# A change to a kernel

A Trainium2 kernel in Tile for eight cores. Each change is traced through the code before it is run; then its result is given, and at the end why.

## The inputs

From the reference program:

~~~python
kernel_name = 'mk_conv_preact_d2_conv_nchw16_9132c0'
~~~

The reference program's inputs, by name, type and shape, before any split over the cores:

~~~text
x: bfloat16 [4, 16, 256, 256]
L0_conv_conv_w: bfloat16 [400, 16, 3, 3]
L0_conv_conv_b: bfloat16 [400]
L1_conv_base_weight: bfloat16 [16, 16, 9, 9]
L1_conv_spline_weight: bfloat16 [16, 16, 9, 9, 8]
L1_conv_spline_scaler: bfloat16 [16, 16, 9, 9]
L1_conv_bias_weight: bfloat16 [16]
~~~

## The kernel

This version passes the check below. Parts that the changes do not touch are left out, as marked.

~~~python
import ml_dtypes
import numpy as np
import concourse.bass as bass
from concourse import libnrt, mybir
BF = mybir.dt.bfloat16
F16 = mybir.dt.float16
F32 = mybir.dt.float32
ALU = mybir.AluOpType
ACT = mybir.ActivationFunctionType
AX = mybir.AxisListType
RING = [0, 1, 2, 3, 5, 6, 7, 8]
U_GROUPS = [
    [(6, 1, 3), (11, 2, 2), (16, 1, 3)],
    [(0, 1, 5), (5, 5, 3)],
    [(20, 1, 5), (9, 5, 3)],
]
PITCH = 260
WROWS = 136
G8 = [list(range(8))]
SEL = 1.0 / 256.0
SHIFT = 60.0
SCALE = float(np.exp(-SHIFT)) * SEL
LIMIT = 140.0
PL = 66 * 256
PLANE = WROWS * PITCH
TW = 488
def input_shard_spec():
    return {"x": (("core_a", "core_b"), None, None, None)}
# ... lines 29 to 38 left out
    mats = np.concatenate([a1, a1j, a2], axis=1).astype(np.float32)
# ... lines 40 to 46 left out
    tab = np.zeros((8, 128, TW), np.float32)
# ... lines 48 to 88 left out
def kernel(tc, ins, outs):
# ... lines 90 to 93 left out
    sc, bias = ins["L1_conv_spline_scaler"], ins["L1_conv_bias_weight"]
# ... lines 95 to 99 left out
    xwh = nc.dram_tensor("x_halo", [16, 2, 5 * PITCH], BF)
    xjd = nc.dram_tensor("x_rows", [2, 16, 64, 256], BF)
    xw = nc.dram_tensor("xw_pad", [16, WROWS, PITCH], BF)
    x1d = nc.dram_tensor("x1_rows", [2, 16, 66, 256], BF)
    wspl_d = nc.dram_tensor("w_spline", [2, 4, 16, 144], F16)
    wbase_d = nc.dram_tensor("w_base", [16, 144], F16)
    gath = nc.dram_tensor("gath_rows", [4, 16, 256, 256], BF)
    pid = nc.sync.partition_id()
    h128 = (pid % 2) * 128
    ctx = tc.sbuf_pool(name="const", bufs=1)
    const = ctx.__enter__()
    tab = const.tile([128, TW], F32, name="tab")
    mats = tab[:, 104:488]
    sel = const.tile([128, 2, 32], BF, name="sel")
    bias_p = const.tile([128, 1], F32, name="bias_p")
    bias_b = const.tile([128, 1], BF, name="bias_b")
    w1 = const.tile([128, 384], BF, name="w1")
    w2 = const.tile([128, 128], BF, name="w2")
    xj = const.tile([128, 8, 2, 256], BF, name="xj")
    xc = const.tile([128, 8, 2, 256], BF, name="xc")
    xh = const.tile([32, 256], BF, name="xh")
    xch = const.tile([32, 256], BF, name="xch")
    xct2 = const.tile([128, 2, 16, PITCH], BF, name="xct2")
    xcts = [xct2[:, i] for i in range(2)]
    x1h = const.tile([32, 256], BF, name="x1h")
    st2 = const.tile([128, 8, 6], F32, name="st2")
    wt = const.tile([128, 2, 4, 3, 32], F16, name="wt")
    ws = const.tile([128, 3, 32], F16, name="ws")
    eps1 = const.tile([128, 1], F32, name="eps1")
    okf = const.tile([128, 1], BF, name="okf")
    w1u = const.tile([128, 384], BF, name="w1u")
    w2u = const.tile([128, 128], BF, name="w2u")
    oneb = const.tile([128, 128], BF, name="oneb")
    cnt_i = const.tile([1, 1], mybir.dt.int32, name="cnt_i")
    nc.vector.memset(oneb[:], 1.0)
    warm = const.tile([128, 1], F32, name="warm")
# ... lines 136 to 138 left out
    ev = const.tile([128, 8, 2], F32, name="ev")
    coll = tc.collective(replica_groups=G8, shared_outs=[gath[:, :, :, :], ev[:]], sems=len(sgroups) + 1)
    cc = coll.__enter__()
    order = tc.manual_schedule(engines={mybir.EngineType.PE, mybir.EngineType.Pool, mybir.EngineType.SP, mybir.EngineType.DVE})
    order.__enter__()
    with tc.sbuf_pool(name="init", bufs=1) as ini, tc.psum_pool(name="psi", bufs=1) as psi:
        swt = ini.tile([128, 2, 9, 72], BF, name="swt")
        sct = ini.tile([128, 2, 9, 9], BF, name="sct")
        bwt = ini.tile([128, 2, 9, 9], BF, name="bwt")
        prod = ini.tile([128, 18, 9, 8], F32, name="prod")
        acc = ini.tile([128, 2, 72], F32, name="acc")
        bac = ini.tile([128, 2, 9], F32, name="bac")
        dif = ini.tile([128, 18, 4], F32, name="dif")
        lh = ini.tile([128, 2, 4, 18], F16, name="lh")
        bh = ini.tile([128, 18], F16, name="bh")
        wv_ = ini.tile([128, 2, 16, 9], F16, name="wv_")
        wb_ = ini.tile([128, 16, 9], F16, name="wb_")
        wsf = ini.tile([128, 3, 2, 16], F32, name="wsf")
        mk2 = ini.tile([128, 3, 16], F32, name="mk2")
        cs = ini.tile([128, 2], F32, name="cs")
        guard = ini.tile([128, 532], BF, name="guard")
        xo = ini.tile([128, 16, 256], BF, name="xo")
        xt_ = ini.tile([128, 16, 256], BF, name="xt_")
        ab = ini.tile([128, 4096], BF, name="ab")
        hl = ini.tile([32, 5, 256], BF, name="hl")
        ahl = ini.tile([32, 1280], BF, name="ahl")
        aw1 = ini.tile([128, 384], F32, name="aw1")
        aw2 = ini.tile([128, 128], F32, name="aw2")
        st = ini.tile([128, 12, 6], F32, name="st")
        s12 = ini.tile([128, 2], F32, name="s12")
        mxs = ini.tile([128, 2], F32, name="mxs")
        r8 = ini.tile([128, 10], BF, name="r8")
        mv = ini.tile([128, 2], F32, name="mv")
        gs = ini.tile([128, 2, 2], F32, name="gs")
        va = ini.tile([128, 2], F32, name="va")
        sd = ini.tile([128, 2], F32, name="sd")
        rs = ini.tile([128, 2], F32, name="rs")
        nb = ini.tile([128, 2], F32, name="nb")
        hs = ini.tile([32, 2], F32, name="hs")
        vb = ini.tile([128, 2], F32, name="vb")
        nba = ini.tile([128, 1], F32, name="nba")
        vb2 = ini.tile([128, 3], F32, name="vb2")
        bs = ini.tile([128, 3], F32, name="bs")
        bm = ini.tile([128, 1], F32, name="bm")
        flag = ini.tile([128, 1], F32, name="flag")
        xn = ini.tile([128, 16, PITCH], BF, name="xn")
        hn = ini.tile([32, 5, PITCH], BF, name="hn")
        hm = ini.tile([32, 4, PITCH], BF, name="hm")
        wn = ini.tile([100, 4, 144], BF, name="wn")
        wr = ini.tile([100, 4, 145], BF, name="wr")
        bn = ini.tile([100, 4, 1], BF, name="bn")
        perm = ini.tile([100, 4, 384], BF, name="perm")
        junk = ini.tile([128, 2048], BF, name="junk")
# ... lines 192 to 201 left out
        for r in range(2):
            src = x[0, :, bass.ds(h128, 128), :]
            src = bass.AP(src.tensor, src.offset + r * 256, [[65536, 16], [512, 64], [1, 256]])
            nc.sync.dma_start(xjd[r, :, :, :], src)
        for j in range(4):
            nc.sync.dma_start(xj[32 * j:32 * j + 32, :, :, :].rearrange("p g q w -> p (g q) w"), bass.AP(xjd, j * 256, [[16384, 32], [1024, 16], [1, 256]]))
# ... lines 208 to 229 left out
        pw1 = psi.tile([128, 384], F32, name="pw1")
        pw2 = psi.tile([128, 128], F32, name="pw2")
# ... lines 232 to 236 left out
        nc.scalar.copy(w1u[:], pw1[:])
        for t in range(3):
            nc.scalar.copy(w2u[32 * t:32 * t + 17, :], pw2[32 * t:32 * t + 17, :])
        nc.scalar.activation(aw1[:], pw1[:], ACT.Abs)
        for t in range(3):
            nc.scalar.activation(aw2[32 * t:32 * t + 17, :], pw2[32 * t:32 * t + 17, :], ACT.Abs)
# ... lines 243 to 251 left out
        wd_ = 4096
# ... lines 253 to 257 left out
        pv_ = psi.tile([128, 2, 10], F32, name="pv_")
        for i in range(2):
            nc.tensor.matmul(pv_[:, i, 0:8], lhsT=guard[:, 128 * i:128 * i + 128], rhs=r8[:, 0:8], start=True, stop=True)
        nc.vector.bn_aggr(mv[:], st[:].rearrange("p a b -> p (a b)"))
        nc.vector.scalar_tensor_tensor(mv[:, 1:2], mv[:, 0:1], mv[:, 0:1], mv[:, 1:2], ALU.mult, ALU.add)
        nc.vector.scalar_tensor_tensor(mv[:], mv[:], 0.75, s12[:], ALU.mult, ALU.add)
        pm = psi.tile([128, 2, 2], F32, name="pm")
        nc.tensor.matmul(pm[:, 0, :], lhsT=mats[:, 0:128], rhs=mv[:], start=True, stop=True)
        nc.tensor.matmul(pm[:, 1, :], lhsT=mats[:, 128:256], rhs=mv[:], start=True, stop=True)
        nc.vector.tensor_copy(gs[:], pm[:])
        nc.vector.tensor_mul(va[:], gs[:, :, 0], gs[:, :, 0])
        nc.vector.tensor_sub(va[:], gs[:, :, 1], va[:])
        nc.scalar.activation(sd[:], va[:], ACT.Sqrt, bias=eps1[:])
        nc.scalar.activation(ahl[:], hl[:].rearrange("p r w -> p (r w)"), ACT.Abs)
        nc.vector.reciprocal(rs[:], sd[:])
        nc.vector.scalar_tensor_tensor(nb[:], gs[:, :, 0], -1.0, rs[:], ALU.mult, ALU.mult)
        nc.vector.tensor_scalar(xn[:, :, 2:258], xo[:], rs[:, 0:1], nb[:, 0:1], ALU.mult, ALU.add)
        nc.sync.dma_start(xw[:, 4:132, :].rearrange("c (s r) w -> c s (r w)", s=8), xn[:].rearrange("p r w -> p (r w)"))
        nc.vector.tensor_mul(hs[:, 0:1], rs[0:32, 1:2], tab[0:32, 16:17])
        nc.vector.tensor_mul(hs[:, 1:2], nb[0:32, 1:2], tab[0:32, 16:17])
        nc.vector.tensor_scalar(hm[:, :, 2:258], hl[:, 1:5, :], hs[:, 0:1], hs[:, 1:2], ALU.mult, ALU.add)
        nc.vector.tensor_scalar(hn[:, :, 2:258], hl[:], rs[0:32, 1:2], nb[0:32, 1:2], ALU.mult, ALU.add)
        for s_ in range(2):
            nc.sync.dma_start(
                bass.AP(xw, (2 if s_ == 0 else 132) * PITCH, [[WROWS * PITCH, 16], [1, (2 + s_) * PITCH]]),
                hm[16 * s_:16 * s_ + 16, s_:2 * s_ + 2, :].rearrange("p r w -> p (r w)"))
        nc.scalar.dma_start(xwh[:, :, :].rearrange("c s m -> s c m"), hn[:].rearrange("p r w -> p (r w)"))
# ... lines 285 to 294 left out
        bd = psi.tile([128, 8], F32, name="bd")
# ... lines 296 to 319 left out
        pv = prod[:].rearrange("p (o k) n s -> p o k (n s)", o=2)
# ... lines 321 to 351 left out
    tctx = tc.sbuf_pool(name="t23", bufs=1, reuse_waits="tile")
    tp = tctx.__enter__()
    ynt = tp.tile([128, 4, 512], F32, name="ynt")
    ynx = [[ynt[:, 2 * i + k] for k in range(2)] for i in range(2)]
    fcount = [0]
    x1 = tp.tile([128, 8, 2, 256], BF, name="x1")
    t2 = tp.tile([128, 2, 33, 256], BF, name="t2")
    t3 = tp.tile([128, 32, 256], BF, name="t3")
    def load_t2(hf, par, k0, n, eng=None):
        q = 64 * hf
        o = (32 * hf + k0) * 256 + (16 * PL if par == 0 else 256)
        (eng or nc.sync).dma_start(t2[q:q + 64, par, k0:k0 + n, :].rearrange("p r w -> p (r w)"), bass.AP(x1d, o, [[0, 4], [PL, 16], [1, n * 256]]))
    def load_t3(hf, p0, n):
        for i in range(2):
            q = 64 * hf + 32 * i
            o = (32 * hf + p0) * 256 + (256 if i else 16 * PL)
            nc.sync.dma_start(t3[q:q + 32, p0:p0 + n, :].rearrange("p r w -> p (r w)"), bass.AP(x1d, o, [[256, 2], [PL, 16], [1, n * 256]]))
    with (
        tc.sbuf_pool(name="s1", bufs=2, reuse_waits="tile") as s1,
        tc.sbuf_pool(name="s1e", bufs=7, reuse_waits="tile") as s1e,
        tc.psum_pool(name="pl", bufs=2, reuse_waits="tile") as pl,
        tc.psum_pool(name="pr", bufs=1, reuse_waits="tile") as pr,
    ):
        def offsets(t):
            res = []
            for (u0, us, n) in U_GROUPS[t]:
                dy, dx = u0 // 5 - 2, u0 % 5 - 2
                step = 1 if us == 1 else (2 if us == 2 else PITCH)
                res.append((dy, dx, step, n))
            return res
        def k1_(lg, rp, first, w=w1):
            for t in range(3):
                nc.tensor.matmul(lg[:, t, :], lhsT=w[:, 128 * t:128 * t + 128], rhs=rp, start=first, stop=not first)
        def k2_(lg, rx, first, w=w2, n=18):
            for t in range(3):
                nc.tensor.matmul(lg[:, t, :], lhsT=w[32 * t:32 * t + n, :], rhs=rx[32 * t:32 * t + n], start=first, stop=not first)
        def post(lg, px, share=False):
            e = s1e.tile([128, 3, 512], BF, name="e")
            ex = s1e.tile([128, 3, 512], BF, name="ex")
            nc.scalar.activation(e[:], lg[:], ACT.Exp)
            exv = ex[:].rearrange("p t (r w) -> p t r w", w=256)
            ev = e[:].rearrange("p t (r w) -> p t r w", w=256)
            if share:
                nc.gpsimd.tensor_mul(exv[:, 2], ev[:, 2], px[:, 2])
                nc.vector.tensor_mul(exv[:, 0:2], ev[:, 0:2], px[:, 0:2])
            else:
                nc.vector.tensor_mul(exv, ev, px)
            return e, ex
        def finish_a(num, den, np_, n, xcv):
            y, nx = ynx[fcount[0] % 2]
            fcount[0] += 1
            nc.vector.tensor_scalar(y[:np_, :n], den, SCALE, None, ALU.add)
            nc.vector.tensor_add(nx[:np_, :n], num, xcv)
            return y, nx
        def finish(num, den, np_, n, xcv, xv, dst, eng):
            y, nx = finish_a(num, den, np_, n, xcv)
            nc.vector.reciprocal(y[:np_, :n], y[:np_, :n])
            eng.tensor_mul(nx[:np_, :n], nx[:np_, :n], y[:np_, :n])
            eng.tensor_add(dst, nx[:np_, :n], xv)
        def load_xt(xt, src, o, pl_, run, eng=None):
            for t in range(3):
                (eng or nc.sync).dma_start(
                    xt[32 * t:32 * t + 16, :, :].rearrange("p r w -> p (r w)")[:, 0:run],
                    bass.AP(src, o, [[pl_, 16], [1, run]]))
        def load_group(gi, pt=None, xt=None):
            if pt is None:
                pt = s1.tile([128, 3, 16, PITCH], BF, name="pt")
                xt = xcts[gi % 2]
            base = gi * (16 * PITCH)
            load_xt(xt, xw, base + (4 * PITCH + 2), PLANE, 16 * PITCH)
            for t in range(3):
                k0 = 0
                for (dy, dx, step, n) in offsets(t):
                    o = base + ((4 + dy) * PITCH + dx + 2)
                    nc.sync.dma_start(
                        pt[16 * k0:16 * (k0 + n), t, :, :].rearrange("p r w -> p (r w)"),
                        bass.AP(xw, o, [[step, n], [PLANE, 16], [1, 16 * PITCH]]),
                    )
                    k0 += n
            return pt, xt
        def load_halo(pt=None, xt=None, eng=None):
            if pt is None:
                pt = s1.tile([128, 3, 16, PITCH], BF, name="pt")
                xt = xcts[1]
            pv = pt[:].rearrange("p t r w -> p t (r w)")
            load_xt(xt, xwh, 2 * PITCH + 2, 10 * PITCH, 1556, eng)
            for t in range(3):
                k0 = 0
                for (dy, dx, step, n) in offsets(t):
                    (eng or nc.sync).dma_start(
                        pv[16 * k0:16 * (k0 + n), t, 0:1556],
                        bass.AP(xwh, (2 + dy) * PITCH + dx + 2, [[step, n], [10 * PITCH, 16], [1, 1556]]))
                    k0 += n
            return pt
        def hv(v):
            return v.rearrange("p r w -> p (r w)")[:, 0:2600].rearrange("p (s w) -> p s w", s=2)[:, :, 0:256]
        def hv3(v):
            return v.rearrange("p t r w -> p t (r w)")[:, :, 0:2600].rearrange("p t (s w) -> p t s w", s=2)[:, :, :, 0:256]
        groups = {}
        if True:
            pt = load_halo(eng=nc.scalar)
            lg = pl.tile([128, 3, 512], F32, name="lg")
            k1_(lg, hv(pt[:, 0]), True)
            k2_(lg, hv(xcts[1]), False)
            he, hex_ = post(lg, hv3(pt[:]))
            def halo_sel():
                num = pr.tile([128, 512], F32, name="num")
                den = pr.tile([128, 512], F32, name="den")
                for ps, src in ((den, he), (num, hex_)):
                    for r in range(2):
                        for t in range(3):
                            nc.tensor.matmul(ps[0:32, 0:256], lhsT=sel[:, r, :], rhs=src[:, t, 256 * r:256 * r + 256], start=(r == 0 and t == 0), stop=(r == 1 and t == 2))
                finish(num[0:32, 0:256], den[0:32, 0:256], 32, 256, xch[:], xh[:], x1h[:], nc.gpsimd)
                nc.gpsimd.dma_start(bass.AP(x1d, 16 * PL, [[PL, 16], [1, 256]]), x1h[0:16, :])
                nc.gpsimd.dma_start(bass.AP(x1d, 65 * 256, [[PL, 16], [1, 256]]), x1h[16:32, :])
            es = {}
            acc_ps = {}
            def sel_units(S, half):
                gi, r = S // 2, S % 2
                if r == 0 and half == 0:
                    acc_ps[gi] = (pr.tile([128, 512], F32, name="den"), pr.tile([128, 512], F32, name="num"))
                ps = acc_ps[gi][half]
                for t in range(3):
                    for j in range(4):
                        nc.tensor.matmul(ps[32 * j:32 * j + 32, :], lhsT=sel[:, r, :], rhs=es[4 * S + j][half][:, t, :], start=(r == 0 and t == 0), stop=(r == 1 and t == 2))
                if r == 1 and half == 1:
                    den, num = acc_ps.pop(gi)
                    if gi < 7:
                        pend.append([gi, *finish_a(num[:], den[:], 128, 512, fl(xc, gi)), 0])
            def fl(v, gi):
                return v[:, gi, :, :].rearrange("p m w -> p (m w)")
            def store_x1(gi):
                for q in range(2):
                    nc.gpsimd.dma_start(bass.AP(x1d, (8 * gi + 4 * q + 1) * 256, [[256, 4], [PL, 32], [1, 256]]), x1[:, gi, q, :])
                for hf, k0, kn in {2: [(0, 0, 9)], 4: [(0, 9, 8)], 6: [(1, 0, 9)]}.get(gi, []):
                    for par in range(2):
                        load_t2(hf, par, k0, kn, nc.gpsimd)
            pend = []
            def finish_step():
                if not pend:
                    return
                it = pend[0]
                gi, y, nx, k = it
                if k < 6:
                    c0, c1 = 512 * k // 6 // 2 * 2, 512 * (k + 1) // 6 // 2 * 2
                    nc.vector.reciprocal(y[:, c0:c1], y[:, c0:c1])
                    it[3] += 1
                    if k == 5:
                        nc.gpsimd.tensor_mul(nx[:], nx[:], y[:])
                        nc.gpsimd.tensor_add(fl(x1, gi), nx[:], fl(xj, gi))
                elif k == 6:
                    it[3] += 1
                else:
                    nc.vector.bn_stats(st2[:, gi, :], fl(x1, gi))
                    store_x1(gi)
                    pend.pop(0)
            for n in range(0, 64, 2):
                S, j = n // 4, n % 4
                gi, r = S // 2, S % 2
                if n == 0:
                    groups[0] = load_group(0)
                if r == 0 and j == 0 and gi < 7:
                    groups[gi + 1] = load_group(gi + 1)
                pt, xt = groups[gi]
                ra = slice(2 * j + r, 2 * j + r + 9, 8)
                rb = slice(2 * j + 2 + r, 2 * j + r + 11, 8)
                lga = pl.tile([128, 3, 512], F32, name="lg")
# ... lines 519 to 522 left out
                lgb = pl.tile([128, 3, 512], F32, name="lg")
# ... lines 524 to 527 left out
                if n == 0:
# ... lines 529 to 548 left out
    okv = nc.values_load(cnt_i[0:1, 0:1], min_val=0, max_val=128)
    order.__exit__(None, None, None)
    with tc.If(okv < 128):
# ... lines 552 to 554 left out
        ):
            mxd = nc.dram_tensor("slow_max", [128, 512], F32)
            mmd = nc.dram_tensor("slow_max16", [16, 512], F32)
            spt = sp.tile([128, 3, 16, PITCH], BF, name="spt")
            sxt = sp.tile([128, 16, PITCH], BF, name="sxt")
            nc.vector.memset(sxt[:], 1.0)
            def slow_block(rp, rx, px, raw_ap, stores):
                lg = spp.tile([128, 3, 512], F32, name="slg")
                k1_(lg, rp, True, w1u)
                k2_(lg, rx, False, w2u, 17)
                ls = sp.tile([128, 3, 512], F32, name="ls")
                nc.vector.tensor_copy(ls[:], lg[:])
                mx = sp.tile([128, 512], F32, name="smx")
                nc.vector.tensor_max(mx[:], ls[:, 0, :], ls[:, 1, :])
                nc.vector.tensor_max(mx[:], mx[:], ls[:, 2, :])
                nc.sync.dma_start(mxd[:, :], mx[:])
                m8 = sp.tile([16, 8, 512], F32, name="m8")
                nc.sync.dma_start(m8[:], bass.AP(mxd, 0, [[512, 16], [8192, 8], [1, 512]]))
                mm = sp.tile([16, 512], F32, name="mm")
                nc.vector.tensor_reduce(mm[:], m8[:].rearrange("p k w -> p w k"), axis=AX.X, op=ALU.max)
                nc.vector.tensor_scalar(mm[:], mm[:], 0.0, None, ALU.max)
                nc.sync.dma_start(mmd[:, :], mm[:])
                nc.sync.dma_start(mx[:], bass.AP(mmd, 0, [[0, 8], [512, 16], [1, 512]]))
                nc.vector.tensor_sub(ls[:], ls[:], mx[:].unsqueeze(1).to_broadcast([128, 3, 512]))
                e = sp.tile([128, 3, 512], BF, name="se")
                ex = sp.tile([128, 3, 512], BF, name="sex")
                nc.scalar.activation(e[:], ls[:], ACT.Exp)
                ec = sp.tile([16, 512], F32, name="sec")
                nc.scalar.activation(ec[:], mm[:], ACT.Exp, scale=-1.0)
                nc.vector.tensor_scalar(ec[:], ec[:], SEL, None, ALU.mult)
                nc.vector.tensor_mul(
                    ex[:].rearrange("p t (r w) -> p t r w", w=256), e[:].rearrange("p t (r w) -> p t r w", w=256), px)
                den = spp.tile([32, 512], F32, name="sden")
                num = spp.tile([32, 512], F32, name="snum")
                for ps, src in ((den, e), (num, ex)):
                    for t in range(3):
                        nc.tensor.matmul(ps[:], lhsT=sel[:, 0, :], rhs=src[:, t, :], start=(t == 0), stop=(t == 2))
                y = sp.tile([16, 512], F32, name="sy")
                nx = sp.tile([16, 512], F32, name="snx")
                raw = sp.tile([16, 2, 256], BF, name="sraw")
                xb = sp.tile([16, 2, 256], BF, name="sxb")
                nc.sync.dma_start(raw[:], raw_ap)
                nc.vector.tensor_add(y[:], den[0:16, :], ec[:])
                nc.vector.reciprocal(y[:], y[:])
                nc.vector.tensor_mul(nx[:].rearrange("p (r w) -> p r w", w=256), ec[:].rearrange("p (r w) -> p r w", w=256), rx[0:16])
                nc.vector.tensor_add(nx[:], nx[:], num[0:16, :])
                nc.vector.tensor_mul(nx[:], nx[:], y[:])
                nc.vector.tensor_add(xb[:].rearrange("p r w -> p (r w)"), nx[:], raw[:].rearrange("p r w -> p (r w)"))
                stores(xb)
            load_halo(spt, sxt)
            def store_halo(xb):
                nc.sync.dma_start(bass.AP(x1d, 16 * PL, [[PL, 16], [1, 256]]), xb[:, 0, :])
                nc.sync.dma_start(bass.AP(x1d, 65 * 256, [[PL, 16], [1, 256]]), xb[:, 1, :])
            slow_block(hv(spt[:, 0]), hv(sxt[:]), hv3(spt[:]), bass.AP(x, 127 * 256, [[65536, 16], [256, 2], [1, 256]]), store_halo)
            with tc.For_i(0, 8, 1) as gi:
                load_group(gi, spt, sxt)
                for j in range(4):
                    for r in range(2):
                        rows = slice(2 * j + r, 2 * j + r + 9, 8)
                        def store(xb, r=r, j=j):
                            nc.sync.dma_start(bass.AP(x1d, gi * 2048 + (r * 16 * PL + (j + 1) * 256), [[PL, 16], [1024, 2], [1, 256]]), xb[:])
                        slow_block(spt[:, 0, rows, 0:256], sxt[:, rows, 0:256], spt[:, :, rows, 0:256],
                                   bass.AP(xjd, gi * 2048 + (r * 262144 + j * 256), [[16384, 16], [1024, 2], [1, 256]]), store)
# ... lines 618 to 625 left out
        tc.sbuf_pool(name="s2", bufs=1, reuse_waits="tile") as s2,
        tc.sbuf_pool(name="s2w", bufs=1, reuse_waits="tile") as s2w,
        tc.psum_pool(name="p2", bufs=2) as p2,
        tc.psum_pool(name="p2s", bufs=1) as p2s,
    ):
# ... lines 631 to 638 left out
        mv = s2.tile([128, 2], F32, name="mv2")
        nc.vector.bn_aggr(mv[:], st2[:].rearrange("p a b -> p (a b)"))
        me = s2.tile([128, 2], F32, name="me2")
# ... lines 642 to 646 left out
        em = s2.tile([128, 2, 8], F32, name="em")
        nc.vector.tensor_mul(em[:], ev[:].rearrange("p r k -> p k r"), tab[:, 0:8].unsqueeze(1).to_broadcast([128, 2, 8]))
        ms = s2.tile([128, 2], F32, name="ms")
        nc.vector.tensor_reduce(ms[:], em[:], axis=AX.X, op=ALU.add)
        pm = p2s.tile([128, 2], F32, name="pm2")
        nc.tensor.matmul(pm[:], lhsT=mats[:, 256:384], rhs=ms[:], start=True, stop=True)
        gs = s2.tile([128, 2], F32, name="gs2")
        nc.vector.tensor_copy(gs[:], pm[:])
        va = s2.tile([128, 1], F32, name="va2")
        nc.vector.tensor_mul(va[:], gs[:, 0:1], gs[:, 0:1])
        nc.vector.tensor_sub(va[:], gs[:, 1:2], va[:])
        sd = s2.tile([128, 1], F32, name="sd2")
        nc.scalar.activation(sd[:], va[:], ACT.Sqrt, bias=eps1[:])
        rs = s2.tile([128, 1], F32, name="rs2")
        nc.vector.reciprocal(rs[:], sd[:])
        nb = s2.tile([128, 1], F32, name="nb2")
        nc.vector.scalar_tensor_tensor(nb[:], gs[:, 0:1], -1.0, rs[:], ALU.mult, ALU.mult)
        zs = s2.tile([128, 1], F32, name="zs")
        nc.vector.tensor_scalar(zs[:], rs[:], 2.5, None, ALU.mult)
        zb = s2.tile([128, 1], F32, name="zb")
        nc.vector.tensor_scalar(zb[:], nb[:], 2.5, tab[:, 17:18], ALU.mult, ALU.add)
        th = s2.tile([128, 1], F32, name="th")
        nc.vector.tensor_mul(th[:], sd[:], tab[:, 18:19])
        nc.vector.tensor_add(th[:], th[:], gs[:, 0:1])
        NG = 2 + 66 * 258
        gt = s2.tile([128, NG], F16, name="gt")
        gm = s2.tile([128, NG], F16, name="gm")
# ... lines 674 to 677 left out
        zero = s2.tile([128, 132], F16, name="zero")
# ... lines 679 to 687 left out
        fbuf = {nm: [s2w.tile([128, 2048], F16, name=f"{nm}{i}") for i in range(2)] for nm in ("fa", "fw", "fw2", "fy2")}
# ... lines 689 to 691 left out
        LAST = len(chunks) - 1
# ... lines 693 to 709 left out
        def feat_b(c):
            a, w, w2q, y2 = ft[c]
            n = w.shape[1] * w.shape[2] * 256
            cut = n * 7 // 8
            wf, qf = (v.rearrange("p a r w -> p (a r w)") for v in (w, w2q))
            nc.scalar.activation(qf[:, 0:cut], wf[:, 0:cut], ACT.Square)
            nc.vector.tensor_mul(qf[:, cut:n], wf[:, cut:n], wf[:, cut:n])
            nc.scalar.activation(y2, a, ACT.Square, scale=2.0)
# ... lines 718 to 731 left out
        def silu(k):
            nc.scalar.activation(sv[:, 4 * k:4 * k + 4, 0:256], t3[:, 4 * k:4 * k + 4, :], ACT.Silu, bias=nb[:], scale=rs[:])
            for kk, row, mc in ((0, 0, 14), (7, 31, 15)):
                if k == kk:
                    nc.vector.tensor_scalar(sv[:, row, 0:256], sv[:, row, 0:256], tab[:, mc:mc + 1], None, ALU.mult)
        def route(arm):
            me = arm.logical % 8
            src = int(arm) % 128
            dst = libnrt.logical_to_physical_core_id(arm.logical - me, arm.node_id_4)
            pa = libnrt.PhysicalAddress.from_phys(dst, node_id=arm.node_id_4)
            mask = libnrt.get_dma_mask_from_physical(src, dst)
            total = 0
            for r_ in range(8):
                s_ = libnrt.logical_to_physical_core_id(arm.logical - me + r_, arm.node_id_4)
                total += bin(libnrt.get_dma_mask_from_physical(s_, dst)).count("1")
            return me, pa, mask, total
        pss, osb = {}, {}
        passes = []
        for fi, src in ((0, gt), (1, gm)):
# ... lines 751 to 755 left out
        def pe(k):
            pss[k] = [p2.tile([128, 256], F32, name=f"ps{hf}") for hf in range(2)]
            for pi, (src, wv, d, dx) in enumerate(passes):
                for j in range(4):
                    for hf in range(2):
                        p0 = 64 * hf
                        if d is None:
                            o = 2 + (4 * k + j) * 258 + dx - 1
                        else:
                            o = 2 + (8 * k + 2 * j + d) * 258 + dx - 1
                        nc.tensor.matmul(pss[k][hf][32 * j:32 * j + 32, :], lhsT=wv[p0:p0 + 64, :], rhs=src[p0:p0 + 64, o:o + 256], start=(pi == 0), stop=(pi == len(passes) - 1))
        def outp(k):
            g = [i for i, (k0, n) in enumerate(sgroups) if k0 <= k < k0 + n][0]
            k0, n = sgroups[g]
            if k == k0:
                osb[g] = [xc[:, (2 * g + hf) % 8] for hf in range(2)]
            for hf in range(2):
                nc.vector.scalar_tensor_tensor(osb[g][hf][:, k - k0, :], pss[k][hf][:], bias_p[:], x1[:, 4 * hf + k // 2, k % 2, :], ALU.add, ALU.add)
            if k == k0 + n - 1:
                send(g)
# ... lines 776 to 790 left out
        with tc.manual_schedule(engines={mybir.EngineType.PE, mybir.EngineType.DVE, mybir.EngineType.Activation, mybir.EngineType.Pool}):
# ... lines 792 to 813 left out
~~~

## The check

Each version is built for the chip and then run in the instruction-level simulator with its race detector on. The run must end, and the outputs must be finite and agree with the reference within bounds. A version can fail by a data race, a semaphore race, a deadlock, NaN or inf, wrong values, a read of memory that it has not written, or a refusal by the build. The simulator fills memory that was never written with NaN and refuses most reads of bytes that still belong to an earlier tile. Tile gives a tile its slot at its first write; tiles of one tag take their slots in the order in which the code first writes them, while other ready work may be reordered; a deadlock over slots is found when the kernel is built.

## Change 1, to the kernel above

~~~diff
--- before.py
+++ after.py
@@ -98,7 +98,7 @@
     perm_d = nc.inline_tensor(perm_np, name="perm_tab")
     tab_d = nc.inline_tensor(tab_np, name="core_tab")
     xwh = nc.dram_tensor("x_halo", [16, 2, 5 * PITCH], BF)
-    xjd = nc.dram_tensor("x_rows", [2, 16, 64, 256], BF)
+    xw0 = nc.dram_tensor("xw_first", [16, 36, PITCH], BF)
     xw = nc.dram_tensor("xw_pad", [16, WROWS, PITCH], BF)
     x1d = nc.dram_tensor("x1_rows", [2, 16, 66, 256], BF)
     wspl_d = nc.dram_tensor("w_spline", [2, 4, 16, 144], F16)
@@ -106,6 +106,9 @@
     gath = nc.dram_tensor("gath_rows", [4, 16, 256, 256], BF)
     pid = nc.sync.partition_id()
     h128 = (pid % 2) * 128
+    def raw_rows(o, dims):
+        src = x[0, :, bass.ds(h128, 128), :]
+        return bass.AP(src.tensor, src.offset + o, dims)
     ctx = tc.sbuf_pool(name="const", bufs=1)
     const = ctx.__enter__()
     tab = const.tile([128, TW], F32, name="tab")
@@ -139,27 +142,89 @@
     ev = const.tile([128, 8, 2], F32, name="ev")
     coll = tc.collective(replica_groups=G8, shared_outs=[gath[:, :, :, :], ev[:]], sems=len(sgroups) + 1)
     cc = coll.__enter__()
-    order = tc.manual_schedule(engines={mybir.EngineType.PE, mybir.EngineType.Pool, mybir.EngineType.SP, mybir.EngineType.DVE})
+    order = tc.manual_schedule(engines={mybir.EngineType.PE, mybir.EngineType.Pool, mybir.EngineType.SP, mybir.EngineType.DVE, mybir.EngineType.Activation})
     order.__enter__()
+    tctx = tc.sbuf_pool(name="t23", bufs=1, reuse_waits="tile")
+    tp = tctx.__enter__()
+    ynt = tp.tile([128, 4, 512], F32, name="ynt")
+    ynx = [[ynt[:, 2 * i + k] for k in range(2)] for i in range(2)]
+    fcount = [0]
+    x1 = tp.tile([128, 8, 2, 256], BF, name="x1")
+    t2 = tp.tile([128, 2, 33, 256], BF, name="t2")
+    t3 = tp.tile([128, 32, 256], BF, name="t3")
+    ptctx = tc.sbuf_pool(name="s1", bufs=2, reuse_waits="tile")
+    s1 = ptctx.__enter__()
+    scr = {id(t): [v, 0] for t, v in ((t2, t2[:].rearrange("p a r w -> p (a r w)")), (t3, t3[:].rearrange("p r w -> p (r w)")))}
+    def carve(t, dims, dtype):
+        rec = scr[id(t)]
+        n = int(np.prod(dims))
+        size = n * (2 if dtype == F32 else 1)
+        v = rec[0][:, rec[1]:rec[1] + size]
+        rec[1] += size + size % 2
+        if dtype != BF:
+            v = v.bitcast(dtype)
+        ax = "abcd"[:len(dims)]
+        return v.rearrange(f"p ({' '.join(ax)}) -> p {' '.join(ax)}", **{k: d for k, d in zip(ax, dims)})
+    def offsets(t):
+        res = []
+        for (u0, us, n) in U_GROUPS[t]:
+            dy, dx = u0 // 5 - 2, u0 % 5 - 2
+            step = 1 if us == 1 else (2 if us == 2 else PITCH)
+            res.append((dy, dx, step, n))
+        return res
+    def load_xt(xt, src, o, pl_, run, eng=None):
+        for t in range(3):
+            (eng or nc.sync).dma_start(
+                xt[32 * t:32 * t + 16, :, :].rearrange("p r w -> p (r w)")[:, 0:run],
+                bass.AP(src, o, [[pl_, 16], [1, run]]))
+    def load_group(gi, pt=None, xt=None, engs=(nc.sync,)):
+        if pt is None:
+            pt = s1.tile([128, 3, 16, PITCH], BF, name="pt")
+            xt = xcts[gi % 2]
+        src, base, plane = (xw, gi * (16 * PITCH) + 4 * PITCH, PLANE) if engs[0] is engs[-1] else (xw0, 2 * PITCH, 36 * PITCH)
+        load_xt(xt, src, base + 2, plane, 16 * PITCH, engs[-1])
+        i = 0
+        for t in range(3):
+            k0 = 0
+            for (dy, dx, step, n) in offsets(t):
+                o = base + (dy * PITCH + dx + 2)
+                (engs[0] if i < 5 else engs[-1]).dma_start(
+                    pt[16 * k0:16 * (k0 + n), t, :, :].rearrange("p r w -> p (r w)"),
+                    bass.AP(src, o, [[step, n], [plane, 16], [1, 16 * PITCH]]),
+                )
+                k0 += n
+                i += 1
+        return pt, xt
+    def load_halo(pv, xv):
+        for t in range(3):
+            nc.sync.dma_start(xv[32 * t:32 * t + 16], bass.AP(xwh, 2 * PITCH + 2, [[10 * PITCH, 16], [1, 1556]]))
+            k0 = 0
+            for (dy, dx, step, n) in offsets(t):
+                nc.sync.dma_start(
+                    pv[t][16 * k0:16 * (k0 + n)],
+                    bass.AP(xwh, (2 + dy) * PITCH + dx + 2, [[step, n], [10 * PITCH, 16], [1, 1556]]))
+                k0 += n
+    def hpair(flat, o):
+        return flat[:, o:o + 2600].rearrange("p (s w) -> p s w", s=2)[:, :, 0:256]
     with tc.sbuf_pool(name="init", bufs=1) as ini, tc.psum_pool(name="psi", bufs=1) as psi:
-        swt = ini.tile([128, 2, 9, 72], BF, name="swt")
-        sct = ini.tile([128, 2, 9, 9], BF, name="sct")
-        bwt = ini.tile([128, 2, 9, 9], BF, name="bwt")
-        prod = ini.tile([128, 18, 9, 8], F32, name="prod")
-        acc = ini.tile([128, 2, 72], F32, name="acc")
-        bac = ini.tile([128, 2, 9], F32, name="bac")
-        dif = ini.tile([128, 18, 4], F32, name="dif")
-        lh = ini.tile([128, 2, 4, 18], F16, name="lh")
-        bh = ini.tile([128, 18], F16, name="bh")
-        wv_ = ini.tile([128, 2, 16, 9], F16, name="wv_")
-        wb_ = ini.tile([128, 16, 9], F16, name="wb_")
-        wsf = ini.tile([128, 3, 2, 16], F32, name="wsf")
-        mk2 = ini.tile([128, 3, 16], F32, name="mk2")
+        swt = carve(t3, (2, 9, 72,), BF)
+        sct = carve(t3, (2, 9, 9,), BF)
+        bwt = carve(t3, (2, 9, 9,), BF)
+        prod = carve(t3, (18, 9, 8,), F32)
+        acc = carve(t3, (2, 72,), F32)
+        bac = carve(t3, (2, 9,), F32)
+        dif = carve(t3, (18, 4,), F32)
+        lh = carve(t3, (2, 4, 18,), F16)
+        bh = carve(t3, (18,), F16)
+        wv_ = carve(t3, (2, 16, 9,), F16)
+        wb_ = carve(t3, (16, 9,), F16)
+        wsf = carve(t3, (3, 2, 16,), F32)
+        mk2 = carve(t3, (3, 16,), F32)
         cs = ini.tile([128, 2], F32, name="cs")
         guard = ini.tile([128, 532], BF, name="guard")
-        xo = ini.tile([128, 16, 256], BF, name="xo")
-        xt_ = ini.tile([128, 16, 256], BF, name="xt_")
-        ab = ini.tile([128, 4096], BF, name="ab")
+        xo = carve(t2, (16, 256,), BF)
+        xt_ = carve(t2, (16, 256,), BF)
+        ab = carve(t2, (4096,), BF)
         hl = ini.tile([32, 5, 256], BF, name="hl")
         ahl = ini.tile([32, 1280], BF, name="ahl")
         aw1 = ini.tile([128, 384], F32, name="aw1")
@@ -181,7 +246,7 @@
         bs = ini.tile([128, 3], F32, name="bs")
         bm = ini.tile([128, 1], F32, name="bm")
         flag = ini.tile([128, 1], F32, name="flag")
-        xn = ini.tile([128, 16, PITCH], BF, name="xn")
+        xn = carve(t2, (16, PITCH,), BF)
         hn = ini.tile([32, 5, PITCH], BF, name="hn")
         hm = ini.tile([32, 4, PITCH], BF, name="hm")
         wn = ini.tile([100, 4, 144], BF, name="wn")
@@ -199,12 +264,10 @@
         nc.sync.dma_start(wn[:], bass.AP(cw, 0, [[144, 100], [14400, 4], [1, 144]]))
         nc.sync.dma_start(perm[:].rearrange("p i m -> p (i m)"), perm_d[:, :])
         nc.sync.dma_start(tab[:], tab_d[bass.ds(pid, 1), :, :].rearrange("a p k -> (a p) k"))
-        for r in range(2):
-            src = x[0, :, bass.ds(h128, 128), :]
-            src = bass.AP(src.tensor, src.offset + r * 256, [[65536, 16], [512, 64], [1, 256]])
-            nc.sync.dma_start(xjd[r, :, :, :], src)
         for j in range(4):
-            nc.sync.dma_start(xj[32 * j:32 * j + 32, :, :, :].rearrange("p g q w -> p (g q) w"), bass.AP(xjd, j * 256, [[16384, 32], [1024, 16], [1, 256]]))
+            for r in range(2):
+                p0 = 32 * j + 16 * r
+                nc.sync.dma_start(xj[p0:p0 + 16].rearrange("p g q w -> p (g q) w"), raw_rows((2 * j + r) * 256, [[65536, 16], [2048, 16], [1, 256]]))
         nc.gpsimd.dma_start(guard[:], guard_d[:, :])
         nc.gpsimd.dma_start(bn[:], bass.AP(cb, 0, [[1, 100], [100, 4], [1, 1]]))
         for oo in range(2):
@@ -234,12 +297,6 @@
         for t in range(3):
             for i in range(4):
                 nc.tensor.matmul(pw2[32 * t:32 * t + 17, :], lhsT=wr[:, i, 128:145], rhs=perm[:, i, 128 * t:128 * t + 128], start=(i == 0), stop=(i == 3))
-        nc.scalar.copy(w1u[:], pw1[:])
-        for t in range(3):
-            nc.scalar.copy(w2u[32 * t:32 * t + 17, :], pw2[32 * t:32 * t + 17, :])
-        nc.scalar.activation(aw1[:], pw1[:], ACT.Abs)
-        for t in range(3):
-            nc.scalar.activation(aw2[32 * t:32 * t + 17, :], pw2[32 * t:32 * t + 17, :], ACT.Abs)
         for k in range(8):
             nc.vector.bn_stats(st[:, k, :], xo[:, 2 * k:2 * k + 2, :].rearrange("p r w -> p (r w)"))
         for k in range(4):
@@ -249,7 +306,43 @@
         xt8 = xt_[:, 8:16, :].rearrange("p r w -> p (r w)")
         nc.scalar.activation(junk[:], xt8, ACT.Identity, scale=1.0 / 8192, accum_out=s12[:, 0:1])
         nc.scalar.activation(junk[:], xt8, ACT.Square, scale=float(1.0 / np.sqrt(8192.0)), accum_out=s12[:, 1:2])
-        wd_ = 4096
+        nc.scalar.copy(w1u[:], pw1[:])
+        for t in range(3):
+            nc.scalar.copy(w2u[32 * t:32 * t + 17, :], pw2[32 * t:32 * t + 17, :])
+        nc.scalar.activation(aw1[:], pw1[:], ACT.Abs)
+        for t in range(3):
+            nc.scalar.activation(aw2[32 * t:32 * t + 17, :], pw2[32 * t:32 * t + 17, :], ACT.Abs)
+        nc.scalar.activation(ahl[:], hl[:].rearrange("p r w -> p (r w)"), ACT.Abs)
+        nc.vector.bn_aggr(mv[:], st[:].rearrange("p a b -> p (a b)"))
+        nc.vector.scalar_tensor_tensor(mv[:, 1:2], mv[:, 0:1], mv[:, 0:1], mv[:, 1:2], ALU.mult, ALU.add)
+        nc.vector.scalar_tensor_tensor(mv[:], mv[:], 0.75, s12[:], ALU.mult, ALU.add)
+        pm = psi.tile([128, 2, 2], F32, name="pm")
+        nc.tensor.matmul(pm[:, 0, :], lhsT=mats[:, 0:128], rhs=mv[:], start=True, stop=True)
+        nc.tensor.matmul(pm[:, 1, :], lhsT=mats[:, 128:256], rhs=mv[:], start=True, stop=True)
+        nc.vector.tensor_max(ab[:, 0:2048], ab[:, 0:2048], ab[:, 2048:4096])
+        nc.vector.tensor_copy(gs[:], pm[:])
+        nc.vector.tensor_mul(va[:], gs[:, :, 0], gs[:, :, 0])
+        nc.vector.tensor_sub(va[:], gs[:, :, 1], va[:])
+        nc.scalar.activation(sd[:], va[:], ACT.Sqrt, bias=eps1[:])
+        nc.vector.reciprocal(rs[:], sd[:])
+        nc.vector.scalar_tensor_tensor(nb[:], gs[:, :, 0], -1.0, rs[:], ALU.mult, ALU.mult)
+        nc.vector.tensor_mul(hs[:, 0:1], rs[0:32, 1:2], tab[0:32, 16:17])
+        nc.vector.tensor_mul(hs[:, 1:2], nb[0:32, 1:2], tab[0:32, 16:17])
+        nc.vector.tensor_scalar(xn[:, :, 2:258], xo[:], rs[:, 0:1], nb[:, 0:1], ALU.mult, ALU.add)
+        nc.scalar.activation(hm[:, :, 2:258], hl[:, 1:5, :], ACT.Identity, scale=hs[:, 0:1], bias=hs[:, 1:2])
+        nc.scalar.dma_start(bass.AP(xw0, 0, [[36 * PITCH, 16], [1, 2 * PITCH]]), hm[0:16, 0:2, :].rearrange("p r w -> p (r w)"))
+        xns = xn[:].rearrange("p r w -> p (r w)")
+        nc.sync.dma_start(bass.AP(xw0, 2 * PITCH, [[36 * PITCH, 16], [1, 16 * PITCH]]), xns[0:128:8])
+        nc.sync.dma_start(bass.AP(xw0, 18 * PITCH, [[36 * PITCH, 16], [1, 3 * PITCH]]), xns[1:128:8, 0:3 * PITCH])
+        pre = load_group(0, engs=(nc.sync, nc.scalar))
+        nc.scalar.activation(hn[:, :, 2:258], hl[:], ACT.Identity, scale=rs[0:32, 1:2], bias=nb[0:32, 1:2])
+        nc.sync.dma_start(xw[:, 4:132, :].rearrange("c (s r) w -> c s (r w)", s=8), xns)
+        for s_ in range(2):
+            nc.sync.dma_start(
+                bass.AP(xw, (2 if s_ == 0 else 132) * PITCH, [[WROWS * PITCH, 16], [1, (2 + s_) * PITCH]]),
+                hm[16 * s_:16 * s_ + 16, s_:2 * s_ + 2, :].rearrange("p r w -> p (r w)"))
+        nc.sync.dma_start(xwh[:, :, :].rearrange("c s m -> s c m"), hn[:].rearrange("p r w -> p (r w)"))
+        wd_ = 2048
         while wd_ > 64:
             wd_ //= 2
             nc.vector.tensor_max(ab[:, 0:wd_], ab[:, 0:wd_], ab[:, wd_:2 * wd_])
@@ -258,30 +351,6 @@
         pv_ = psi.tile([128, 2, 10], F32, name="pv_")
         for i in range(2):
             nc.tensor.matmul(pv_[:, i, 0:8], lhsT=guard[:, 128 * i:128 * i + 128], rhs=r8[:, 0:8], start=True, stop=True)
-        nc.vector.bn_aggr(mv[:], st[:].rearrange("p a b -> p (a b)"))
-        nc.vector.scalar_tensor_tensor(mv[:, 1:2], mv[:, 0:1], mv[:, 0:1], mv[:, 1:2], ALU.mult, ALU.add)
-        nc.vector.scalar_tensor_tensor(mv[:], mv[:], 0.75, s12[:], ALU.mult, ALU.add)
-        pm = psi.tile([128, 2, 2], F32, name="pm")
-        nc.tensor.matmul(pm[:, 0, :], lhsT=mats[:, 0:128], rhs=mv[:], start=True, stop=True)
-        nc.tensor.matmul(pm[:, 1, :], lhsT=mats[:, 128:256], rhs=mv[:], start=True, stop=True)
-        nc.vector.tensor_copy(gs[:], pm[:])
-        nc.vector.tensor_mul(va[:], gs[:, :, 0], gs[:, :, 0])
-        nc.vector.tensor_sub(va[:], gs[:, :, 1], va[:])
-        nc.scalar.activation(sd[:], va[:], ACT.Sqrt, bias=eps1[:])
-        nc.scalar.activation(ahl[:], hl[:].rearrange("p r w -> p (r w)"), ACT.Abs)
-        nc.vector.reciprocal(rs[:], sd[:])
-        nc.vector.scalar_tensor_tensor(nb[:], gs[:, :, 0], -1.0, rs[:], ALU.mult, ALU.mult)
-        nc.vector.tensor_scalar(xn[:, :, 2:258], xo[:], rs[:, 0:1], nb[:, 0:1], ALU.mult, ALU.add)
-        nc.sync.dma_start(xw[:, 4:132, :].rearrange("c (s r) w -> c s (r w)", s=8), xn[:].rearrange("p r w -> p (r w)"))
-        nc.vector.tensor_mul(hs[:, 0:1], rs[0:32, 1:2], tab[0:32, 16:17])
-        nc.vector.tensor_mul(hs[:, 1:2], nb[0:32, 1:2], tab[0:32, 16:17])
-        nc.vector.tensor_scalar(hm[:, :, 2:258], hl[:, 1:5, :], hs[:, 0:1], hs[:, 1:2], ALU.mult, ALU.add)
-        nc.vector.tensor_scalar(hn[:, :, 2:258], hl[:], rs[0:32, 1:2], nb[0:32, 1:2], ALU.mult, ALU.add)
-        for s_ in range(2):
-            nc.sync.dma_start(
-                bass.AP(xw, (2 if s_ == 0 else 132) * PITCH, [[WROWS * PITCH, 16], [1, (2 + s_) * PITCH]]),
-                hm[16 * s_:16 * s_ + 16, s_:2 * s_ + 2, :].rearrange("p r w -> p (r w)"))
-        nc.scalar.dma_start(xwh[:, :, :].rearrange("c s m -> s c m"), hn[:].rearrange("p r w -> p (r w)"))
         nc.vector.tensor_max(ahl[:, 0:640], ahl[:, 0:640], ahl[:, 640:1280])
         nc.vector.tensor_max(ahl[:, 0:320], ahl[:, 0:320], ahl[:, 320:640])
         nc.vector.tensor_reduce(mxs[0:32, 1:2], ahl[:, 0:320], axis=AX.X, op=ALU.max)
@@ -349,14 +418,6 @@
                 if dy:
                     nc.gpsimd.tensor_add(wsf[:, :, r, :], wsf[:, :, r, :], mk2[:])
         nc.gpsimd.tensor_copy(ws[:].rearrange("p a b -> p (a b)"), wsf[:].rearrange("p a r b -> p (a r b)"))
-    tctx = tc.sbuf_pool(name="t23", bufs=1, reuse_waits="tile")
-    tp = tctx.__enter__()
-    ynt = tp.tile([128, 4, 512], F32, name="ynt")
-    ynx = [[ynt[:, 2 * i + k] for k in range(2)] for i in range(2)]
-    fcount = [0]
-    x1 = tp.tile([128, 8, 2, 256], BF, name="x1")
-    t2 = tp.tile([128, 2, 33, 256], BF, name="t2")
-    t3 = tp.tile([128, 32, 256], BF, name="t3")
     def load_t2(hf, par, k0, n, eng=None):
         q = 64 * hf
         o = (32 * hf + k0) * 256 + (16 * PL if par == 0 else 256)
@@ -367,18 +428,10 @@
             o = (32 * hf + p0) * 256 + (256 if i else 16 * PL)
             nc.sync.dma_start(t3[q:q + 32, p0:p0 + n, :].rearrange("p r w -> p (r w)"), bass.AP(x1d, o, [[256, 2], [PL, 16], [1, n * 256]]))
     with (
-        tc.sbuf_pool(name="s1", bufs=2, reuse_waits="tile") as s1,
         tc.sbuf_pool(name="s1e", bufs=7, reuse_waits="tile") as s1e,
         tc.psum_pool(name="pl", bufs=2, reuse_waits="tile") as pl,
         tc.psum_pool(name="pr", bufs=1, reuse_waits="tile") as pr,
     ):
-        def offsets(t):
-            res = []
-            for (u0, us, n) in U_GROUPS[t]:
-                dy, dx = u0 // 5 - 2, u0 % 5 - 2
-                step = 1 if us == 1 else (2 if us == 2 else PITCH)
-                res.append((dy, dx, step, n))
-            return res
         def k1_(lg, rp, first, w=w1):
             for t in range(3):
                 nc.tensor.matmul(lg[:, t, :], lhsT=w[:, 128 * t:128 * t + 128], rhs=rp, start=first, stop=not first)
@@ -394,6 +447,9 @@
             if share:
                 nc.gpsimd.tensor_mul(exv[:, 2], ev[:, 2], px[:, 2])
                 nc.vector.tensor_mul(exv[:, 0:2], ev[:, 0:2], px[:, 0:2])
+            elif isinstance(px, list):
+                for t in range(3):
+                    nc.vector.tensor_mul(exv[:, t], ev[:, t], px[t])
             else:
                 nc.vector.tensor_mul(exv, ev, px)
             return e, ex
@@ -408,56 +464,16 @@
             nc.vector.reciprocal(y[:np_, :n], y[:np_, :n])
             eng.tensor_mul(nx[:np_, :n], nx[:np_, :n], y[:np_, :n])
             eng.tensor_add(dst, nx[:np_, :n], xv)
-        def load_xt(xt, src, o, pl_, run, eng=None):
-            for t in range(3):
-                (eng or nc.sync).dma_start(
-                    xt[32 * t:32 * t + 16, :, :].rearrange("p r w -> p (r w)")[:, 0:run],
-                    bass.AP(src, o, [[pl_, 16], [1, run]]))
-        def load_group(gi, pt=None, xt=None):
-            if pt is None:
-                pt = s1.tile([128, 3, 16, PITCH], BF, name="pt")
-                xt = xcts[gi % 2]
-            base = gi * (16 * PITCH)
-            load_xt(xt, xw, base + (4 * PITCH + 2), PLANE, 16 * PITCH)
-            for t in range(3):
-                k0 = 0
-                for (dy, dx, step, n) in offsets(t):
-                    o = base + ((4 + dy) * PITCH + dx + 2)
-                    nc.sync.dma_start(
-                        pt[16 * k0:16 * (k0 + n), t, :, :].rearrange("p r w -> p (r w)"),
-                        bass.AP(xw, o, [[step, n], [PLANE, 16], [1, 16 * PITCH]]),
-                    )
-                    k0 += n
-            return pt, xt
-        def load_halo(pt=None, xt=None, eng=None):
-            if pt is None:
-                pt = s1.tile([128, 3, 16, PITCH], BF, name="pt")
-                xt = xcts[1]
-            pv = pt[:].rearrange("p t r w -> p t (r w)")
-            load_xt(xt, xwh, 2 * PITCH + 2, 10 * PITCH, 1556, eng)
-            for t in range(3):
-                k0 = 0
-                for (dy, dx, step, n) in offsets(t):
-                    (eng or nc.sync).dma_start(
-                        pv[16 * k0:16 * (k0 + n), t, 0:1556],
-                        bass.AP(xwh, (2 + dy) * PITCH + dx + 2, [[step, n], [10 * PITCH, 16], [1, 1556]]))
-                    k0 += n
-            return pt
-        def hv(v):
-            return v.rearrange("p r w -> p (r w)")[:, 0:2600].rearrange("p (s w) -> p s w", s=2)[:, :, 0:256]
-        def hv3(v):
-            return v.rearrange("p t r w -> p t (r w)")[:, :, 0:2600].rearrange("p t (s w) -> p t s w", s=2)[:, :, :, 0:256]
         groups = {}
         if True:
-            pt = load_halo(eng=nc.scalar)
-            lg = pl.tile([128, 3, 512], F32, name="lg")
-            k1_(lg, hv(pt[:, 0]), True)
-            k2_(lg, hv(xcts[1]), False)
-            he, hex_ = post(lg, hv3(pt[:]))
+            t3f = scr[id(t3)][0]
+            hpv = [t3f[:, 1556 * (t + 1):1556 * (t + 2)] for t in range(3)]
+            hp = [hpair(t3f, 1556 * (t + 1)) for t in range(3)]
+            hx = hpair(t3f, 0)
             def halo_sel():
                 num = pr.tile([128, 512], F32, name="num")
                 den = pr.tile([128, 512], F32, name="den")
-                for ps, src in ((den, he), (num, hex_)):
+                for ps, src in ((den, hes[0]), (num, hes[1])):
                     for r in range(2):
                         for t in range(3):
                             nc.tensor.matmul(ps[0:32, 0:256], lhsT=sel[:, r, :], rhs=src[:, t, 256 * r:256 * r + 256], start=(r == 0 and t == 0), stop=(r == 1 and t == 2))
@@ -505,13 +521,21 @@
                     nc.vector.bn_stats(st2[:, gi, :], fl(x1, gi))
                     store_x1(gi)
                     pend.pop(0)
+            groups[0] = pre
+            nc.gpsimd.memset(t3f[:, 0:1556], 1.0)
+            hes = [None, None]
             for n in range(0, 64, 2):
                 S, j = n // 4, n % 4
                 gi, r = S // 2, S % 2
-                if n == 0:
-                    groups[0] = load_group(0)
                 if r == 0 and j == 0 and gi < 7:
                     groups[gi + 1] = load_group(gi + 1)
+                if n == 0:
+                    load_halo(hpv, t3f[:, 0:1556])
+                if n == 8:
+                    lg = pl.tile([128, 3, 512], F32, name="lg")
+                    k1_(lg, hp[0], True)
+                    k2_(lg, hx, False)
+                    hes[:] = post(lg, hp)
                 pt, xt = groups[gi]
                 ra = slice(2 * j + r, 2 * j + r + 9, 8)
                 rb = slice(2 * j + 2 + r, 2 * j + r + 11, 8)
@@ -525,7 +549,7 @@
                 k1_(lgb, pt[:, 0, rb, 0:256], False)
                 es[n + 1] = post(lgb, pt[:, :, rb, 0:256])
                 finish_step()
-                if n == 0:
+                if n == 8:
                     halo_sel()
                 if S:
                     sel_units(S - 1, j // 2)
@@ -546,6 +570,7 @@
             nc.vector.tensor_add(fl(x1, 7), nx[:], fl(xj, 7))
             nc.vector.bn_stats(st2[:, 7, :], fl(x1, 7))
             store_x1(7)
+    ptctx.__exit__(None, None, None)
     okv = nc.values_load(cnt_i[0:1, 0:1], min_val=0, max_val=128)
     order.__exit__(None, None, None)
     with tc.If(okv < 128):
@@ -582,8 +607,9 @@
                 ec = sp.tile([16, 512], F32, name="sec")
                 nc.scalar.activation(ec[:], mm[:], ACT.Exp, scale=-1.0)
                 nc.vector.tensor_scalar(ec[:], ec[:], SEL, None, ALU.mult)
-                nc.vector.tensor_mul(
-                    ex[:].rearrange("p t (r w) -> p t r w", w=256), e[:].rearrange("p t (r w) -> p t r w", w=256), px)
+                for t in range(3):
+                    nc.vector.tensor_mul(
+                        ex[:, t].rearrange("p (r w) -> p r w", w=256), e[:, t].rearrange("p (r w) -> p r w", w=256), px[t])
                 den = spp.tile([32, 512], F32, name="sden")
                 num = spp.tile([32, 512], F32, name="snum")
                 for ps, src in ((den, e), (num, ex)):
@@ -601,11 +627,13 @@
                 nc.vector.tensor_mul(nx[:], nx[:], y[:])
                 nc.vector.tensor_add(xb[:].rearrange("p r w -> p (r w)"), nx[:], raw[:].rearrange("p r w -> p (r w)"))
                 stores(xb)
-            load_halo(spt, sxt)
+            spf = spt[:].rearrange("p t r w -> p t (r w)")
+            sxf = sxt[:].rearrange("p r w -> p (r w)")
+            load_halo([spf[:, t, 0:1556] for t in range(3)], sxf[:, 0:1556])
             def store_halo(xb):
                 nc.sync.dma_start(bass.AP(x1d, 16 * PL, [[PL, 16], [1, 256]]), xb[:, 0, :])
                 nc.sync.dma_start(bass.AP(x1d, 65 * 256, [[PL, 16], [1, 256]]), xb[:, 1, :])
-            slow_block(hv(spt[:, 0]), hv(sxt[:]), hv3(spt[:]), bass.AP(x, 127 * 256, [[65536, 16], [256, 2], [1, 256]]), store_halo)
+            slow_block(hpair(spf[:, 0], 0), hpair(sxf, 0), [hpair(spf[:, t], 0) for t in range(3)], bass.AP(x, 127 * 256, [[65536, 16], [256, 2], [1, 256]]), store_halo)
             with tc.For_i(0, 8, 1) as gi:
                 load_group(gi, spt, sxt)
                 for j in range(4):
@@ -613,8 +641,8 @@
                         rows = slice(2 * j + r, 2 * j + r + 9, 8)
                         def store(xb, r=r, j=j):
                             nc.sync.dma_start(bass.AP(x1d, gi * 2048 + (r * 16 * PL + (j + 1) * 256), [[PL, 16], [1024, 2], [1, 256]]), xb[:])
-                        slow_block(spt[:, 0, rows, 0:256], sxt[:, rows, 0:256], spt[:, :, rows, 0:256],
-                                   bass.AP(xjd, gi * 2048 + (r * 262144 + j * 256), [[16384, 16], [1024, 2], [1, 256]]), store)
+                        slow_block(spt[:, 0, rows, 0:256], sxt[:, rows, 0:256], [spt[:, t, rows, 0:256] for t in range(3)],
+                                   raw_rows(gi * 4096 + (2 * j + r) * 256, [[65536, 16], [2048, 2], [1, 256]]), store)
             for gi in range(8):
                 for q in range(2):
                     nc.sync.dma_start(x1[:, gi, q, :], bass.AP(x1d, (8 * gi + 4 * q + 1) * 256, [[256, 4], [PL, 32], [1, 256]]))
~~~

### Trace

1. The hunks, in order.
- `xjd` is dropped and `xw0` [16, 36, 260] is added in DRAM. `raw_rows` builds an AP on `x`.
- Activation joins the engines of `manual_schedule`.
- Pools `t23` and `s1` open before `init`. `carve` cuts the init scratch out of `t2` and `t3`.
- `load_group` gains `engs` and the `xw0` source. `load_halo` now takes views.
- `xj` is loaded straight from `x`.
- The init statistics are reordered. Group 0 is loaded early as `pre`, and `hm` and `hn` move to ACT.
- `pt` leaves the stage-1 `with`. `post` accepts a list for `px`.
- The halo patches move into `t3f`. The halo logits and `halo_sel` move from before and at `n == 0` to `n == 8`. PSUM tags touched: `lg` (pool `pl`, bufs=2), `num` and `den` (pool `pr`, bufs=1). SBUF tags touched: `e` and `ex` (bufs=7).
- `s1` closes after stage 1. The slow path uses lists and `raw_rows`.

2. Carve sizes, in 2-byte elements. `t2` holds 2·33·256 = 16896. It gives `xo` 4096, `xt_` 4096, `ab` 4096 and `xn` 4160, in all 16448. `t3` holds 8192. It gives 1296 + 162 + 162 + 2592 + 288 + 36 + 144 + 144 + 18 + 288 + 144 + 192 + 96 = 5562. `prod` starts at 1620, which is even, so the float32 view is 4-byte aligned; the later float32 offsets (4212, 4500, 4536, 5274, 5466) are even too. The carving fits and is legal.

3. Halo views. The third patch view starts at 4668, and `flat[:, o:o + 2600]` ends at 7268, below 8192. It reads 0..255 and 1300..1555 of each block, inside the 1556 elements that were loaded. Each `t` fills 8·16 = 128 partitions (3+2+3, 5+3, 5+3). Rows 16 and 17 of each 32-row strip of `hx`, read by `k2_` with n=18, come from `nc.gpsimd.memset(t3f[:, 0:1556], 1.0)`. Whether 1.0 is the value that `xct2` held in row 17 rests on left-out lines. The memset and the halo DMAs overlap the carved `swt`, `prod` and others, but they are accesses to the same tile `t3`, so their dependencies are tracked.

4. Does group 0 read unwritten bytes of `xw0`? The writes cover rows 0-1 (`hm`), 2-17 (`xns[0:128:8]`) and 18-20 (`xns[1:128:8, 0:3 * PITCH]`), that is elements 0..5459 of each plane. The lowest read is dy=-2, dx=-2, at 520 - 520 - 2 + 2 = 0. The highest is dy=2, dx=2, starting at 520 + 520 + 4 = 1044 and ending before 5204. All of it is inside. The partition step of 8 is in dim 0, and partition 8c+s matches the `c s (r w)` store. The pad columns of `xn` and `hm` are set, if at all, in left-out lines.

5. Space. `s1` now overlaps `init`, but the large init tiles have moved into `t2` and `t3`. What remains in `init` (about 25 KiB) is less than the later `s1e`, 2·7·3072 = 43008 bytes, which already stood beside `t23` and `s1`. The peak does not grow.

6. ACT in program order. The Sqrt waits for `va` from DVE. DVE reaches `va` after `pm` from PE, which waits for `mv`, which waits for `s12`, and ACT writes `s12` earlier in its own order. The `xw0` DMA on ACT waits for `hm`, written just before it. The group-0 DMAs on ACT wait for SP stores of `xn`, which DVE produces without needing later ACT work. No cycle shows in the printed lines.

7. Slots of `e` and `ex` at n = 8. Four tiles of S=1 (4..7), the halo pair, then 8 and 9 make 7 per tag, which fits. At n = 10, `ex` needs an extra slot, which `sel_units(1, 1)` frees on PE. The wait sits on DVE, while PE can pass `lgb` without those products. This closes, provided PE gets through n = 8.

8. Slots of `num` and `den`. `halo_sel` allocates `pr.tile(..., name="num")` and `name="den"`; `sel_units` allocates the same two names from the same pool, bufs=1. Do they really share a slot? One bank is 2 KiB per partition and there are 8, as the Trainium skill's PSUM page states. `pl` takes 2·3 = 6 banks and `pr` takes 2, in all 8, so nothing is left for a second pair.

9. The trips by hand.
- n = 0 and 2: S=0, so no `sel_units`. With the old condition `halo_sel` ran at n = 0, on empty slots.
- n = 4: S=1, j=0, `sel_units(0, 0)`: gi=0, r=0, half=0, so `acc_ps[0]` is created. The `den` slot is taken by matmuls with `start=(r == 0 and t == 0)`.
- n = 6: `sel_units(0, 1)` writes `num` with r=0. Both groups stay open, since `stop=(r == 1 and t == 2)`.
- n = 8: S=2, j=0. `halo_sel()` stands before `if S: sel_units(S - 1, j // 2)`, so the halo matmuls come first on PE. Next would be `sel_units(1, 0)`: gi=0, r=1, half=0, into the same old `den`.
- n = 10: `sel_units(1, 1)` completes `num`, pops `acc_ps[0]`, and `finish_a` reads both on DVE. Only then are the old tiles finished with.

10. Can the halo tiles get their slots at n = 8? The first write of the new `den` must wait for the last accesses of the old one: the matmuls of `sel_units(1, 0)`, then `finish_a` emitted at n = 10. Those matmuls stand later on PE than the halo's own, and PE is among the `manual_schedule` engines, so its program order is kept. The halo matmul waits for matmuls that are queued behind it. `num` has the same circle through `sel_units(1, 1)`.

11. Could anything release the old tiles early? The old `den` is still used after the request, through `ps = acc_ps[gi][half]`. `reuse_waits="tile"` is a reuse policy and supplies no second slot. No `acc_ps.pop` runs before n = 10 in the printed code. The left-out lines inside the loop body hold part of the logits work and of the n == 0 branch; the calls that matter here are printed. The circle stands on every schedule.

12. Remaining places. The `px` lists match both callers of `slow_block` and the halo `post`. The `raw_rows` strides, 2048 elements per 8 rows with a start of (2j+r)·256, reproduce the old `xjd` addressing: old row 4m+j of parity r is image row 8m+2j+r. In the slow path gi·4096 is 16 rows, also right. Nothing here fails sooner.

13. Weighing. The row-17 value (step 3) and the left-out pad memsets remain unseen possibilities. The slot circle over `den` and `num` at n = 8 is certain from the printed lines and is met while the kernel is built, before any value exists. The forecast is a deadlock: the move of `halo_sel` from n == 0 to n == 8 puts it inside the open accumulation of group 0.

Verdict before the run: it deadlocks (chance of passing: 4 in 100).

### Result

The version deadlocked.

~~~text
concourse.bass_interp.DeadlockException: Deadlock detected!
Tile den_591 (needed by I-592, InstMatmult from kernel.py::479) is waiting for a slot of tag 'den' (without tag= or offset=, a tile's tag is its name) of pool 'pr' (bufs=1); all of that tag's slots are held by den_494.
If the tiles on a line above must be live at the same time, raise bufs= for their tag or give some of them another tag.
Core 0, ins I-593, InstMatmult from kernel.py::479 deadlocked waiting for instruction I-592, InstMatmult from kernel.py::479 to start in instruction I-593
Core 0, ins I-594, InstMatmult from kernel.py::479 deadlocked waiting for instruction I-593, InstMatmult from kernel.py::479 to start in instruction I-594
Core 0, ins I-602, InstMatmult from kernel.py::479 deadlocked waiting for instruction I-601, InstMatmult from kernels/tile_own_b
~~~

## Trying a fix

Steps 9 and 10 found this. `den_591` is the halo's `den`, first written by I-592 (kernel.py::479); `den_494` is group 0's, open until `finish_a` at n == 10. I-593 and I-594 queue behind I-592; the message's last line is cut.

~~~diff
--- before.py
+++ after.py
@@ -550,5 +550,5 @@
                 es[n + 1] = post(lgb, pt[:, :, rb, 0:256])
                 finish_step()
-                if n == 8:
+                if n == 12:
                     halo_sel()
                 if S:
~~~

At n == 12 group 0's `finish_a` is already issued and `sel_units(2, 0)` comes later, so both slots fall free. The held halo pair keeps `e` and `ex` at 7; `ex` at n == 10 waits only for `sel_units(1, 1)`, which PE reaches. Groups 0 and 1 now share `ynx[0]`, safe if a left-out line likely gives a second `finish_step` per trip. Halo row 17 and unseen pads remain the main risks. Chance of passing: 80 in 100.

The patched version passed the check.

The run confirms that `halo_sel` at n == 12 builds and that the outputs pass; the patched version was not run on a chip. The patch cures the fault: it moves the halo call two trips later, since `n` steps by 2, and still ahead of the `store_x1(2)` whose `load_t2` reads the halo row. What it gives up is small: the halo's `e` and `ex` stay held until the halo matmuls of n == 12. The forecast's second `finish_step` per trip was a guess at left-out lines; the pass fits it but does not show it.

## Why change 1 failed

The rule is slot reuse: with bufs=1, the first write of a new tile waits for every use of the old one, and a use queued behind that write on an engine kept in program order can never come. The slot count is in the code; the message names the held slot. Before the change the halo call ran at n == 0, when no accumulation was open.

On a chip. The build stops while the instructions are being ordered, so no program exists and nothing reaches a chip.

The trace in hindsight. Steps 9 and 10 decided it. The message shows `den`; the `num` circle of step 10 was not reported by itself. The printed sizes left in `init` in step 5 add up to 22840 bytes, about 22.3 KiB before padding, rather than about 25 KiB; its conclusion stands. The doubts of steps 3 and 4 about row 17 and the pad columns rested on left-out lines; the patched version keeps the memset and the stores and passes, so the check accepts both. Step 7's count of 7 at n == 8 holds in the patched version, but there the halo pair is not released at that trip, so both `ex` tiles of n == 10 wait for `sel_units(1, 1)`. Step 13 named no second certain fault, and none appeared.

To carry over. When a call that takes a tile is moved, find the tiles of the same tag that may still hold all its slots there. Check that for at least one slot no remaining use of the old tile, read or write, has to wait for the new tile's first write, for example through an engine kept in program order or through a data dependence.
